# A change to a kernel

A Trainium2 kernel in raw Bass. Each change is traced through the code before it is run; then its result is given, and at the end why.

## The inputs

The reference program's inputs, by name, type and shape:

~~~text
x: float32 [32, 64, 1024]
itok_B_0_15: int32 [32]
L0_cond_weights: float32 [16, 64, 64]
L0_ffn_w: float32 [1024, 1024]
L0_ffn_b: float32 [1024]
L1_cond_weights: float32 [16, 64, 64]
L1_ffn_q_weight: int32 [1024, 1024]
L1_ffn_q_scale: float32 [16384]
L1_ffn_bias: float32 [1024]
L1_ffn_lora_A: float32 [8, 1024]
L1_ffn_lora_B: float32 [1024, 8]
~~~

## The kernel

This version passes the check below. Parts that the changes do not touch are left out, as marked.

~~~python
from contextlib import ExitStack
import numpy as np
import concourse.bass as bass
from concourse import mybir
F32 = mybir.dt.float32
F32R = mybir.dt.float32r
I32 = mybir.dt.int32
ALU = mybir.AluOpType
ACT = mybir.ActivationFunctionType
P = 128
BANK = 512
THRESHOLD = 0.05
LORA_SCALING = 32.0 / 8.0
NF4_LEVELS = [-1.0, -0.6961928009986877, -0.5250730514526367, -0.39491748809814453,
              -0.28444138169288635, -0.18477343022823334, -0.09105003625154495, 0.0,
              0.07958029955625534, 0.16093020141124725, 0.24611230194568634, 0.33791524171829224,
              0.44070982933044434, 0.5626170039176941, 0.7229568362236023, 1.0]
NF4_ZERO = 7
def line_through(a, level_a, b, level_b):
    f = np.float32
    want = (f(level_a), f(level_b))
    def near(v):
        up = down = f(v)
        yield up
        for _ in range(200):
            up, down = np.nextafter(up, f(9)), np.nextafter(down, f(-9))
            yield up
            yield down
# ... lines 29 to 33 left out
def nf4_lines():
    f = np.float32
    lv = [f(x) for x in NF4_LEVELS]
    z = NF4_ZERO
    def first_line(a, b):
        want = abs(lv[a]), abs(lv[b])
        middle = (float(want[1]) - float(want[0])) / (b - a)
        for i in range(-8, 9):
            slope = f(middle + i * float(np.spacing(f(abs(middle)))))
            offset = f(-a * float(slope))
            add = f(float(want[0]) - (a * float(slope) + float(offset)))
            if all(f(f(q * float(slope) + float(offset)) + add) == w for q, w in zip((a, b), want)):
                return (float(slope), float(offset)), float(add)
        raise ValueError("no such line")
    sides = []
    for way in (1, -1):
        line, add = first_line(z + way, z + 2 * way)
        lines = [line]
        for k in (3, 5, 7):
            a, b = z + way * k, z + way * (k + 1)
            lines.append(line_through(a, abs(lv[a]), b, abs(lv[b])) if b >= 0 else (-0.5, 1.0))
        sides.append((lines, add))
    for q in range(16):
        value = []
        for lines, add in sides:
            first, *others = (f(q * float(f(s)) + float(f(o))) for s, o in lines)
            value.append(max(f(first + f(add)), *others, f(0)))
        assert value[0] - value[1] == lv[q], q
    return sides
def build(nc, x, itok, mix0, w0, b0, mix1, q_weight, q_scale, b1, lora_a, lora_b, out):
    B, C, T = x.shape
    NCOND = mix0.shape[0]
    G = q_scale.shape[0] * 64 // T // T * (T // 64)
    R = lora_a.shape[0]
    NT = B * C // P
    KB = T // P
    NH = T // BANK
    HB = KB // NH
    ND = KB * NH
    GH = G // NH
    NL = 4
    NC = NL - 1
    LR = 2
    SP = 3
    QS = 3
    NM = 4
    LAST = 2 * NT - 1
    F = 4
    XS = 4
    WARM = 10
    SB = NT + 4
    NP = (2 * NT - SB) // 2
    assert C * 2 == P and NH == 2 and ND == NT and G == 16 and R == 8
    sides = nf4_lines()
    x_v = x.rearrange("(t s) c f -> t (s c) f", s=2)
    out_v = out.rearrange("(t s) c f -> t (s c) f", s=2)
    w0_v = w0.rearrange("(k p) o -> k p o", p=P)
    q_v = q_weight.rearrange("(h o p) (k i) -> h k p o i", h=NH, p=P, i=P)
    scale_v = q_scale.rearrange("(o p g) -> p o g", p=P, g=G)
    lora_b_v = lora_b.rearrange("(o p) r -> p o r", p=P)
    BOTH = (2, 4, 6)
    SIGNED = tuple(k for k in range(KB) if k not in BOTH)
    ABS = (0, 1, 3, 2, 5, 4, 7, 6)
    B11, B21, B22, B12, T1, T2, T3, T4 = range(8)
    PIECES = [(j + HB * (r // 2), (0, 1, 1, 0)[r]) for j in range(HB) for r in range(4)]
    BLOCK = (B11, B12, B22, B21)
    A12, A11, S1, S2, S3, S4, A22 = range(7)
    PRODUCTS = ((A12, B21, 0), (A11, B11, 1), (S1, T1, 2), (S2, T2, 3), (S3, T3, 0), (S4, B22, 1),
                (A22, T4, 2))
    NPR = len(PRODUCTS)
    U, V = range(2)
    TAKES = ((0, 0, 0), (1, 0, 0), (3, U, None), (2, V, None), (4, 1, 0), (4, 1, 1), (5, 0, 1), (6, 1, 0))
    NTK = len(TAKES)
    SUMS = ((U, 1, 0), (V, 1, 1), (V, 0, 1))
    W_ORDER = (T1, T2, B11, B21, B22, T3, B12)
    NTS = 12
    COMPLETE = ((T1, 3), (T3, 5), (T2, 6), (T4, 10))
    def share(total, m):
        m = min(m, NH * NT - 3)
        whole = 3 * NH * F + 10 * (NH * (NT - F) - 3)
        return total * (3 * min(m, NH * F) + 10 * max(0, m - NH * F)) // whole
    def sums_by(m):
        return NTS * HB * (m - NH * NT) // (NH * (SB - NT))
    def ready_in(d):
        return next(m for m in range(NH * NT) if share(2 * NC * ND, m + 1) >= 2 * NC * (d + 1))
    def turned_in(d):
        return max(NH * F, ready_in(d) + 2)
    def bank_of(q):
        if q >= NH * NT:
            return q % F
        return q % F if q < 2 * F else (q - 2 * F) % 3
    def had_bank(q):
        return max((p for p in range(q) if bank_of(p) == bank_of(q)), default=-1)
    with ExitStack() as ctx:
        def sb(name, shape, dt, until=ctx):
            return until.enter_context(nc.sbuf_tensor(name, shape, dt))
        def ps(name, shape):
            return ctx.enter_context(nc.psum_tensor(name, shape, F32))
        def sem(name):
            return ctx.enter_context(nc.semaphore(name))
        tok = sb("tok", [1, B], I32)
        b_raw = sb("b_raw", [P, KB, R], F32)
        X = sb("X", [P, XS, T], F32)
        hh = sb("hh", [P, 2, KB, P], F32R)
        hl = sb("hl", [P, 2, KB, P], F32R)
        ys = sb("ys", [P, F, BANK], F32)
        col_scale = sb("col_scale", [P, T], F32)
        bias = sb("bias", [P, T], F32)
        bias1 = sb("bias1", [P, T], F32)
        mix = sb("mix", [P, NM, P], F32)
        loraA = sb("loraA", [P, T], F32R)
        loraB = sb("loraB", [P, T], F32R)
        scales = sb("scales", [P, KB, G], F32)
        ident = sb("ident", [P, P], F32)
        ones = sb("ones", [P, P], F32)
        q_raw = sb("q_raw", [P, QS, HB, P], I32)
        side_p = sb("side_p", [P, SP, BANK], F32)
        side_n = sb("side_n", [P, BANK], F32)
        with ExitStack() as first_use:
            T0 = sb("T0", [P, NH, KB, BANK], F32R, first_use)
        W_T4 = sb("W_T4", [P, 2, HB, BANK], F32R)
        side_S1 = sb("side_S1", [P, 2, BANK], F32R)
        plain_sums = sb("plain_sums", [P, NH * KB - 2 * HB - 2, BANK], F32)
        with ExitStack() as first_use:
            x_first = sb("x_first", [P, F, T], F32, first_use)
        W01 = sb("W01", [P, NPR, 2, HB // 2, BANK], F32R)
        with ExitStack() as first_use:
            w_in = sb("w_in", [P, KB, T], F32, first_use)
            h23 = sb("h23", [P, 2, 2, KB, P], F32R, first_use)
            a_in = sb("a_in", [P, T], F32, first_use)
            b_wide = sb("b_wide", [P, KB, P], F32, first_use)
        W23 = sb("W23", [P, NPR, 2, HB // 2, BANK], F32R)
        def w1(part, c, j):
            if c == T4:
                return W_T4[:, part, j, :]
            return (W01, W23)[j // 2][:, W_ORDER.index(c), part, j % 2, :]
        def w_raw(k, n):
            return w_in[:, k, n * BANK:(n + 1) * BANK]
        a_raw = a_in[:, :]
        def high(g):
            if g in (2, 3):
                return h23[:, 0, g - 2, :, :]
            return hh[:, g % 2, :, :]
        def low(g):
            if g in (2, 3):
                return h23[:, 1, g - 2, :, :]
            return hl[:, g % 2, :, :]
        def x_of(g):
            if g < F:
                return x_first[:, g, :]
            return X[:, g % XS, :]
        def half(g, n):
            return x_of(g)[:, n * BANK:(n + 1) * BANK]
        def side(o, part):
            places = {A12: (0, 0), A11: (0, 1), S2: (1, 0), S3: (1, 1)}
            if o in places:
                buf, h = places[o]
                return (hh, hl)[part][:, buf, h * HB:(h + 1) * HB, :]
            if o == S1:
                at = side_S1[:, part, :]
            else:
                at = w1(part, B12, {S4: 0, A22: 2}[o])
            return at.rearrange("p (b c) -> p b c", b=HB)
        def plain(i):
            return plain_sums[:, i, :]
        xT = ps("xT", [P, NH, HB, P])
        acc = ps("acc", [P, F, BANK])
        spare = ps("spare", [P, 2, BANK])
        wT = acc[:, 3, :].rearrange("p (b c) -> p b c", b=HB)
        wT_flat = acc[:, 3, :]
        def turned(g, h):
            if g in (1, 3):
                return acc[:, 2 + h, :].rearrange("p (b c) -> p b c", b=HB)
            if g >= SB and g % 2:
                return spare[:, h, :].rearrange("p (b c) -> p b c", b=HB)
            return xT[:, h, :, :]
        def turned_flat(g, h):
            return turned(g, h).rearrange("p b c -> p (b c)")
        def flat(h):
            return xT[:, h, :, :].rearrange("p b c -> p (b c)")
# ... lines 214 to 216 left out
        s_spill = [sem(f"s_spill{t}") for t in range(F)]
# ... lines 218 to 232 left out
        s_acc = sem("s_acc")
# ... lines 234 to 256 left out
        s_loraB = sem("s_loraB")
        s_line = sem("s_line")
        s_max = sem("s_max")
        s_lev = sem("s_lev")
        s_wn = sem("s_wn")
        s_wT = sem("s_wT")
        s_Wh = sem("s_Wh")
        s_Wl = sem("s_Wl")
        s_res1 = sem("s_res1")
        s_T = sem("s_T")
        s_Th = sem("s_Th")
        def need(eng, s, v):
            if v > 0:
                eng.wait_ge(s, v)
        def bank_free(eng, q):
            left = had_bank(q)
            if left >= NH * NT:
                eng.wait_ge(s_res1, left - NH * NT + 1)
            elif left >= 0:
                eng.wait_ge(s_ys, left + 1)
        def tile_done(eng, t):
            eng.wait_ge(s_res0, F + t + 1 if t < F else NH * (t + 1))
        def t_plain(c):
            return plain({T1: 1, T3: 3, T2: 4, T4: 5}[c])
        def sum_of(i):
            return ys[:, i, :]
        def arrived(eng, g):
            if g < F:
                eng.wait_ge(s_x0[g], 16)
            else:
                eng.wait_ge(s_xin[g % XS], 16 * (g // XS))
        def left_count(g):
            return 16 * (g // XS + (1 if g >= SB + 2 * (NP - 1) else 0))
        def taken(p, a):
            return NTK * p + a + 1
        def load_condition(eng, g, s):
            table = mix1 if g >= NT else mix0
            c = eng.value_load(tok[0:1, 2 * (g % NT) + s:2 * (g % NT) + s + 1],
                               min_val=0, max_val=NCOND - 1)
            eng.dma_start(mix[s * C:(s + 1) * C, g % NM, s * C:(s + 1) * C],
                          table[bass.ds(c, 1)].rearrange("a c d -> c (a d)")
                          ).then_inc(s_mix[g % NM], 16)
        def load_weights(eng, k, n):
            eng.dma_start(w_raw(k, n), w0_v[k][:, n * BANK:(n + 1) * BANK]).then_inc(s_win[n * KB + k], 16)
        def last_of(tile, n=None):
            return max(a for a in range(NTK) if TAKES[a][1] == tile and TAKES[a][2] is not None
                       and n in (None, TAKES[a][2]))
        block = ctx.enter_context(nc.Block())
        @block.sync
        def _(sp):
            def load_x(g):
                if g < F:
                    sp.dma_start(x_of(g), x_v[g]).then_inc(s_x0[g], 16)
                    return
                if g // XS > 1:
                    sp.wait_ge(s_left[g % XS], left_count(g - XS))
                src = out_v[g - NT] if g >= NT else x_v[g]
                sp.dma_start(x_of(g), src).then_inc(s_xin[g % XS], 16)
            def load_mix(g):
                need(sp, s_xT, NH * (g - NM + 1))
                for s in range(2):
                    load_condition(sp, g, s)
            def load_q(d):
                k, n = PIECES[d]
                need(sp, s_line, 2 * NL * (d - QS + 1))
                sp.dma_start(q_raw[:, d % QS, :, :], q_v[n, k]).then_inc(s_qin[d % QS], 16)
            def spill(t):
                tile_done(sp, t)
                sp.dma_start(out_v[t], x_of(t)).then_inc(s_spill[t] if t < F else s_left[t % XS], 16)
            def store_one(g):
                sp.wait_ge(s_res1, NH * (g - NT + 1))
                sp.dma_start(out_v[g - NT], x_of(g)).then_inc(s_left[g % XS], 16)
            def store(p, tile):
                g = SB + 2 * p + tile
                sp.wait_ge(s_take, taken(p, last_of(tile)))
                sp.dma_start(out_v[g - NT], x_of(g)).then_inc(s_left[g % XS], 16)
            def store_half(p, tile, n):
                g = SB + 2 * p + tile
                sp.wait_ge(s_take, taken(p, last_of(tile, n)))
                sp.dma_start(out_v[g - NT][:, n * BANK:(n + 1) * BANK], half(g, n)
                             ).then_inc(s_left[g % XS], 16)
# ... lines 338 to 409 left out
            for t in range(F):
                sp.wait_ge(s_spill[t], 16)
            for k in range(XS):
                g = max(g for g in range(F, LAST + 1) if g % XS == k)
                sp.wait_ge(s_left[k], left_count(g))
        @block.gpsimd
        def _(pool):
            def add_bias(g):
                arrived(pool, g)
                pool.wait_ge(s_b1 if g >= NT else s_b0, 16)
                pool.wait_ge(s_xT, NH * (g + 1))
                pool.tensor_tensor(x_of(g), x_of(g), (bias1 if g >= NT else bias)[:, :], ALU.add
                                   ).then_inc(s_xb, 1)
            def result_half(q):
                t, n = q % F, q // F
                pool.wait_ge(s_xb, t + 1)
                pool.wait_ge(s_ys, q + 1)
                pool.tensor_tensor(half(t, n), half(t, n), ys[:, t, :], ALU.add).then_inc(s_res0, 1)
            def result(g):
                pool.wait_ge(s_xb, g + 1)
                pool.wait_ge(s_ys, NH * (g + 1))
                at = NH * g % F
                pool.tensor_tensor(x_of(g), x_of(g),
                                   ys[:, at:at + NH, :].rearrange("p a f -> p (a f)"), ALU.add
                                   ).then_inc(s_res0, NH)
            def sums(n, start, stop):
                cols = slice(n * BANK, (n + 1) * BANK)
                for j in range(start, stop):
                    pool.wait_ge(s_abs, n * KB + j + 1)
                    if j == 1:
                        pool.tensor_tensor(col_scale[:, cols], w_raw(ABS[0], n), w_raw(ABS[1], n),
                                           ALU.add).then_inc(s_sum, 1)
                    else:
                        pool.wait_ge(s_sum, n * (KB - 1) + j - 1)
                        pool.tensor_tensor(col_scale[:, cols], col_scale[:, cols],
                                           w_raw(ABS[j], n), ALU.add).then_inc(s_sum, 1)
            def weight(d):
                k, n = PIECES[d]
                lev = side_p[:, d % SP, :]
                pool.wait_ge(s_max, 2 * NC * (d + 1))
                pool.tensor_tensor(lev, lev, side_n[:, :], ALU.subtract).then_inc(s_lev, 1)
                pool.wait_ge(s_lev, d + 1)
                sc = scales[:, n * HB:(n + 1) * HB, 2 * k:2 * k + 2].unsqueeze(3).to_broadcast(
                    [P, HB, 2, P // 2])
                lev4 = lev.rearrange("p (o g i) -> p o g i", o=HB, g=2)
                pool.tensor_tensor(lev4, lev4, sc, ALU.mult).then_inc(s_wn, 1)
            def weights_of(m):
                for d in range(ND):
                    if ready_in(d) == m:
                        weight(d)
            def low_side(p, i):
                o = (S1, S2, S3, S4)[i - 1]
                pool.wait_ge(s_sideh, NPR * p + o + 1)
                pool.tensor_tensor(side(o, 1).rearrange("p b c -> p (b c)"), plain(i),
                                   side(o, 0).rearrange("p b c -> p (b c)").bitcast(F32), ALU.subtract
                                   ).then_inc(s_Sl, 1)
            def add_sum(p, i):
                which, tile, n = SUMS[i]
                pool.wait_ge(s_xb, SB + 2 * p + tile + 1)
                pool.wait_ge(s_take, taken(p, 2 + which))
                t = half(SB + 2 * p + tile, n)
                pool.tensor_tensor(t, t, sum_of(which), ALU.add).then_inc(s_sum2, 1)
            pool.memset(ident[:, :], 0.0).then_inc(s_zero, 1)
            pool.wait_ge(s_zero, 1)
# ... lines 474 to 519 left out
        def _(act):
            def high_x(g, h):
                act.wait_ge(s_xT, NH * g + h + 1)
                if g >= F and h == 0:
                    act.wait_ge(s_acc, F + g - 3 if g < F + 2 else NH * (g - 1))
                act.activation(high(g)[:, h * HB:(h + 1) * HB, :], turned(g, h), ACT.Copy
                               ).then_inc(s_hh, 1)
            def signs(n, k):
                i = n * KB + k
                act.wait_ge(s_win[i], 16)
                need(act, s_T0, i - 1)
                act.activation(spare[:, i % 2, :], w_raw(k, n), ACT.Sign).then_inc(s_sign, 1)
                act.wait_ge(s_sign, n * len(SIGNED) + SIGNED.index(k) + 1)
            def absolute(n, k):
                if k in BOTH:
                    act.wait_ge(s_T0, n * KB + k + 1)
                act.activation(w_raw(k, n), w_raw(k, n), ACT.Abs).then_inc(s_abs, 1)
            def colscale(n):
                act.wait_ge(s_colsum, n + 1)
                act.activation(col_scale[:, n * BANK:(n + 1) * BANK], flat(n), ACT.Copy,
                               scale=1.0 / T).then_inc(s_colscale, 1)
            def lines(start, stop):
                for u in range(start, stop):
                    d, number = divmod(u, 2 * NL)
                    sign, j = divmod(number, NL)
                    slope, offset = sides[sign][0][j]
                    if number == 0:
                        act.wait_ge(s_qin[d % QS], 16 * (d // QS + 1))
                    if j == 0 and sign == 0:
                        need(act, s_wT, d - SP + 1)
                        dst = side_p[:, d % SP, :]
                    elif j == 0:
                        need(act, s_lev, d)
                        dst = side_n[:, :]
                    else:
                        c = NC * sign + j - 1
                        need(act, s_max, 2 * NC * d + c - LR + 1)
                        if d == 0:
                            act.wait_ge(s_T0, NH * KB)
                        dst = spare[:, c % LR, :]
                    act.activation(dst, q_raw[:, d % QS, :, :].rearrange("p o i -> p (o i)"), ACT.Copy,
                                   scale=slope, bias=offset).then_inc(s_line, 1)
            def high_w(d):
                act.wait_ge(s_wT, d + 1)
                if d == 0:
                    act.wait_ge(s_acc, NH * F)
                act.activation(w1(0, BLOCK[d % 4], d // 4), wT_flat, ACT.Copy).then_inc(s_Wh, 1)
            def high_sums(start, stop):
                for u in range(start, stop):
                    j, step = divmod(u, NTS)
                    for c, at in COMPLETE:
                        if step + 1 == at:
                            act.wait_ge(s_T, u + 1)
                            if u + 1 == COMPLETE[0][1]:
                                for t in range(F):
                                    act.wait_ge(s_spill[t], 16)
                            act.activation(w1(0, c, j), t_plain(c), ACT.Copy).then_inc(s_Th, 1)
            def high_A(p, o, h):
                g = SB + 2 * p + (o == A22)
                act.wait_ge(s_xT, NH * g + h + 1)
                if p == 0:
                    act.wait_ge(s_acc, NH * SB if o == A22 else NH * (SB - 1))
                else:
                    act.wait_ge(s_prod, NPR * (p - 1) + o + 1)
                act.activation(side(o, 0), turned(g, h), ACT.Copy).then_inc(s_sideh, 1)
            def copy_A21(p):
                act.wait_ge(s_xT, NH * (SB + 2 * p + 1) + 1)
                if p == 0:
                    act.wait_ge(s_T, NTS * HB)
                else:
                    act.wait_ge(s_S, 4 * p)
                act.activation(plain(0), turned_flat(SB + 2 * p + 1, 0), ACT.Copy).then_inc(s_c21, 1)
            def high_S(p, i):
                o = (S1, S2, S3, S4)[i - 1]
                act.wait_ge(s_S, 4 * p + i)
                if p == 0:
                    act.wait_ge(s_acc, NH * SB)
                else:
                    act.wait_ge(s_prod, NPR * (p - 1) + o + 1)
                act.activation(side(o, 0).rearrange("p b c -> p (b c)"), plain(i), ACT.Copy
                               ).then_inc(s_sideh, 1)
            def copy_product(p):
                act.wait_ge(s_prod, NPR * p + 2)
                if p == 0:
                    act.wait_ge(s_res0, NH * NT)
                else:
                    act.wait_ge(s_take, taken(p - 1, 2))
                act.activation(sum_of(2), acc[:, PRODUCTS[1][2], :], ACT.Copy).then_inc(s_p1, 1)
            def left_A(p):
                high_A(p, A12, 1)
                high_A(p, A11, 0)
            def left_S(p):
                copy_A21(p)
                for i in range(1, 5):
                    high_S(p, i)
                high_A(p, A22, 1)
# ... lines 616 to 651 left out
            colscale(0)
            signs(1, 5)
            absolute(1, 5)
            absolute(1, 4)
            signs(1, 7)
            absolute(1, 7)
            absolute(1, 6)
            act.wait_ge(s_ain, 64)
            act.activation(loraA[:, :], a_raw, ACT.Copy).then_inc(s_ah, 1)
            per = 2 * NL * ND
            for g in range(SB):
                if g == 1:
                    colscale(1)
                if g == 2:
                    for h in range(NH):
                        act.wait_ge(s_bT, h + 1)
                        act.activation(loraB[:, h * BANK:(h + 1) * BANK], flat(h), ACT.Copy
                                       ).then_inc(s_loraB, 1)
                for m in (NH * g, NH * g + 1):
                    for d in range(ND):
                        if turned_in(d) == m - 1:
                            high_w(d)
                    if F <= g < SB - 1 and m % NH == 0:
                        high_x(g + 1, 0)
                        high_x(g + 1, 1)
                    elif m == NH * SB - 2:
                        left_A(0)
                    if g < NT:
                        lines(share(per, m), share(per, m + 1))
                    else:
                        high_sums(sums_by(m), sums_by(m + 1))
                    if m == NH * F - 2:
                        high_x(F, 0)
                        high_x(F, 1)
            left_S(0)
            for p in range(NP):
                copy_product(p)
                if p + 1 < NP:
                    left_A(p + 1)
                    left_S(p + 1)
        @block.vector
        def _(dve):
            def low_x(g, h):
                dve.wait_ge(s_hh, NH * g + h + 1)
                blocks = slice(h * HB, (h + 1) * HB)
                dve.tensor_tensor(low(g)[:, blocks, :], turned(g, h),
                                  high(g)[:, blocks, :].bitcast(F32), ALU.subtract
                                  ).then_inc(s_hl, 1)
            def ternary(n, k):
                i = n * KB + k
                if k in SIGNED:
                    dve.wait_ge(s_abs, n * KB + ABS.index(k) + 1)
                else:
                    dve.wait_ge(s_win[i], 16)
                    need(dve, s_T0, i - 1)
                    dve.tensor_scalar(spare[:, i % 2, :], w_raw(k, n), -THRESHOLD, None, ALU.is_le
                                      ).then_inc(s_neg, 1)
                    dve.wait_ge(s_neg, n * len(BOTH) + BOTH.index(k) + 1)
                dve.scalar_tensor_tensor(T0[:, n, k, :], w_raw(k, n), THRESHOLD, spare[:, i % 2, :],
                                         ALU.is_ge, ALU.mult if k in SIGNED else ALU.subtract
                                         ).then_inc(s_T0, 1)
            def leave_y(q):
                n = q // F if q < 2 * F else q % NH
                dve.wait_ge(s_acc, q + 1)
                if q >= NH * NT:
                    g = q // NH
# ... lines 718 to 723 left out
                dve.tensor_tensor(ys[:, q % F, :], acc[:, bank_of(q), :],
                                  col_scale[:, n * BANK:(n + 1) * BANK], ALU.mult).then_inc(s_ys, 1)
            def maxima(start, stop):
                for v in range(start, stop):
                    d, c = divmod(v, 2 * NC)
                    sign, j = divmod(c, NC)
                    dst = side_n[:, :] if sign else side_p[:, d % SP, :]
                    dve.wait_ge(s_line, 2 * NL * d + NL * sign + j + 2)
                    if j > 0:
                        dve.wait_ge(s_max, v)
                    if j == 0:
                        ins = dve.scalar_tensor_tensor(dst, dst, sides[sign][1], spare[:, c % LR, :],
                                                       ALU.add, ALU.max)
                    elif j == 1:
                        ins = dve.scalar_tensor_tensor(dst, dst, 0.0, spare[:, c % LR, :],
                                                       ALU.max, ALU.max)
                    else:
                        ins = dve.tensor_tensor(dst, dst, spare[:, c % LR, :], ALU.max)
                    ins.then_inc(s_max, 1)
            def low_w(d):
                at = (BLOCK[d % 4], d // 4)
                dve.wait_ge(s_Wh, d + 1)
                dve.tensor_tensor(w1(1, *at), wT_flat, w1(0, *at).bitcast(F32), ALU.subtract
                                  ).then_inc(s_Wl, 1)
            def sums_of_blocks(start, stop):
                for u in range(start, stop):
                    j, step = divmod(u, NTS)
                    def block(c, part):
                        return w1(part, c, j).bitcast(F32)
                    def combine(out, a, b, op, after):
                        dve.wait_ge(s_T, NTS * j + after) if j or after else None
                        dve.tensor_tensor(out, a, b, op).then_inc(s_T, 1)
                    def low_part(c):
                        dve.wait_ge(s_Th, 4 * j + 1 + [i for i, _ in COMPLETE].index(c))
                        dve.tensor_tensor(w1(1, c, j), t_plain(c), block(c, 0), ALU.subtract
                                          ).then_inc(s_T, 1)
                    if step == 0:
                        dve.wait_ge(s_Wl, 4 * (j + 1))
                        dve.wait_ge(s_acc, NH * NT)
                        combine(plain(0), block(B12, 0), block(B12, 1), ALU.add, 0)
                    elif step == 1:
                        combine(plain(1), plain(0), block(B11, 0), ALU.subtract, 1)
                    elif step == 2:
                        combine(plain(1), plain(1), block(B11, 1), ALU.subtract, 2)
                    elif step == 3:
                        combine(plain(2), block(B22, 0), block(B22, 1), ALU.add, 0)
                    elif step == 4:
                        combine(plain(3), plain(2), plain(0), ALU.subtract, 4)
                    elif step == 5:
                        combine(plain(4), plain(2), plain(1), ALU.subtract, 4)
                    elif step == 6:
                        low_part(T1)
                    elif step == 7:
                        combine(plain(5), block(B21, 0), plain(4), ALU.subtract, 6)
                    elif step == 8:
                        low_part(T3)
                    elif step == 9:
                        combine(plain(5), plain(5), block(B21, 1), ALU.add, 8)
                    elif step == 10:
                        low_part(T2)
                    else:
                        low_part(T4)
            def low_A(p, o, h):
                g = SB + 2 * p + (o == A22)
                dve.wait_ge(s_sideh, NPR * p + o + 1)
                dve.tensor_tensor(side(o, 1), turned(g, h), side(o, 0).bitcast(F32), ALU.subtract
                                  ).then_inc(s_Al, 1)
            def sum_S(p, i):
                g = SB + 2 * p
                if p > 0:
                    dve.wait_ge(s_Sl, 4 * (p - 1) + i)
                if i == 1:
                    dve.wait_ge(s_c21, p + 1)
                    dve.wait_ge(s_xT, NH * (g + 2))
                    ins = dve.tensor_tensor(plain(1), turned_flat(g + 1, 1), plain(0), ALU.add)
                if i == 2:
                    dve.wait_ge(s_S, 4 * p + 1)
                    ins = dve.tensor_tensor(plain(2), plain(1), turned_flat(g, 0), ALU.subtract)
                if i == 3:
                    ins = dve.tensor_tensor(plain(3), turned_flat(g, 0), plain(0), ALU.subtract)
                if i == 4:
                    dve.wait_ge(s_S, 4 * p + 2)
                    ins = dve.tensor_tensor(plain(4), turned_flat(g, 1), plain(2), ALU.subtract)
                ins.then_inc(s_S, 1)
            def take(p, a):
                i, tile, n = TAKES[a]
                dve.wait_ge(s_prod, NPR * p + i + 1)
                bank = acc[:, PRODUCTS[i][2], :]
                if i == 1:
# ... lines 813 to 830 left out
                t = half(SB + 2 * p + tile, n)
                dve.tensor_tensor(t, t, bank, ALU.add).then_inc(s_take, 1)
            for where, value in ((mix[:, :, :], 0.0), (b_wide[:, :, :], 0.0), (ones[:, :], 1.0),
                                 (a_raw, 0.0)):
# ... lines 835 to 865 left out
            for c in (32, 96):
                dve.tensor_tensor(b_wide[:, :, c:c + R], b_raw[:, :, :], b_wide[:, :, 0:R],
                                  ALU.subtract).then_inc(s_b4, 1)
            dve.wait_ge(s_ah, 1)
            dve.tensor_tensor(loraA[64:P, :], a_raw[64:P, :], loraA[64:P, :].bitcast(F32),
                              ALU.subtract).then_inc(s_al, 1)
            leave_y(2)
            per = 2 * NC * ND
            for g in range(SB):
                for m in (NH * g, NH * g + 1):
                    if g >= F:
                        leave_y(m - 1)
                    for d in range(ND):
                        if turned_in(d) == m - 1:
                            low_w(d)
                    if F <= g < SB - 1 and m % NH == 0:
                        low_x(g + 1, 0)
                        low_x(g + 1, 1)
                    elif m == NH * SB - 2:
                        low_A(0, A12, 1)
                        low_A(0, A11, 0)
                    if g < NT:
                        maxima(share(per, m), share(per, m + 1))
                    else:
                        sums_of_blocks(sums_by(m), sums_by(m + 1))
                    if m == NH * SB - 1:
                        for i in range(1, 5):
                            sum_S(0, i)
                    if m == NH * F - 2:
                        low_x(F, 0)
                        low_x(F, 1)
                    if g < F and m % NH == 0:
                        leave_y(F - 1 + g)
            leave_y(NH * SB - 1)
            low_A(0, A22, 1)
            for p in range(NP):
                for a in range(NTK):
                    take(p, a)
                    if p + 1 < NP and a == 5:
                        low_A(p + 1, A12, 1)
                        low_A(p + 1, A11, 0)
                    if p + 1 < NP and a == 6:
                        for i in range(1, 5):
                            sum_S(p + 1, i)
# ... lines 910 to 912 left out
        def _(pe):
            def mixed(g):
# ... lines 915 to 922 left out
                elif g == SB + 1:
                    pe.wait_ge(s_max, 2 * NC * ND)
                elif g > SB + 1:
                    p = (g - SB) // 2 - 1
# ... lines 927 to 933 left out
            def first(g, n, h):
# ... lines 935 to 945 left out
                if h == 1:
                    mm.then_inc(s_acc, 1)
            def main(g, n):
                q = NH * g + n
# ... lines 950 to 952 left out
                for k in range(KB):
                    if g < NT:
                        terms = [(high(g), T0[:, n, k, :]), (low(g), T0[:, n, k, :])]
                    else:
                        if g == NT:
                            pe.wait_ge(s_Wl, PIECES.index((k, n)) + 1)
                        c = ((B11, B12), (B21, B22))[k // HB][n]
                        wh, wl = w1(0, c, k % HB), w1(1, c, k % HB)
                        terms = [(high(g), wh), (low(g), wh), (high(g), wl)]
                    for j, (a, b) in enumerate(terms):
                        mm = pe.matmul(acc[:, bank_of(q), :], a[:, k, :], b,
                                       start=(k == 0 and j == 0),
                                       stop=(k == KB - 1 and j == len(terms) - 1))
                mm.then_inc(s_acc, 1)
            def left_ready(p, o):
                if o in (A12, A11, A22):
                    pe.wait_ge(s_Al, 3 * p + {A12: 1, A11: 2, A22: 3}[o])
                else:
                    pe.wait_ge(s_Sl, 4 * p + {S1: 1, S2: 2, S3: 3, S4: 4}[o])
            def right_ready(c):
                if c in (T1, T2, T3, T4):
                    pe.wait_ge(s_T, NTS * (HB - 1) + {T1: 7, T3: 9, T2: 11, T4: 12}[c])
            def bank_left(p, i):
                bank = PRODUCTS[i][2]
                had = [k for k in range(NPR) if PRODUCTS[k][2] == bank]
                before = [k for k in had if k < i]
                if before:
                    pe.wait_ge(s_take, taken(p, max(a for a in range(NTK) if TAKES[a][0] == before[-1])))
                elif p > 0:
                    pe.wait_ge(s_take, taken(p - 1, max(a for a in range(NTK) if TAKES[a][0] == had[-1])))
                else:
                    q = max(q for q in range(NH * SB) if bank_of(q) == bank)
                    pe.wait_ge(s_res1, q - NH * NT + 1)
            def product(p, i):
# ... lines 987 to 998 left out
            def column_sums(n):
                pe.wait_ge(s_sum, (n + 1) * (KB - 1))
                pe.wait_ge(s_fill, 3)
                pe.wait_ge(s_hl, NH * 3)
                pe.matmul(flat(n), ones[:, :], col_scale[:, n * BANK:(n + 1) * BANK],
                          start=True, stop=True).then_inc(s_colsum, 1)
            def turn_b():
                pe.wait_ge(s_ident, 1)
                pe.wait_ge(s_b4, 5)
                pe.wait_ge(s_colscale, NH)
                for o in range(KB):
                    mm = pe.transpose(xT[:, o // HB, o % HB, :], b_wide[:, o, :], ident[:, :])
                    if o % HB == HB - 1:
                        mm.then_inc(s_bT, 1)
            def turn_w(d):
                k, n = PIECES[d]
                pe.wait_ge(s_wn, d + 1)
                pe.wait_ge(s_ys, NH * F)
                need(pe, s_Wl, d)
                for j in range(HB):
                    pe.matmul(wT[:, j, :], side_p[:, d % SP, j * P:(j + 1) * P], ident[:, :],
                              is_transpose=True, start=(j == 0), stop=False)
                pe.matmul(wT_flat, loraA[:, k * P:(k + 1) * P], loraB[:, n * BANK:(n + 1) * BANK],
                          start=False, stop=True).then_inc(s_wT, 1)
            pe.wait_ge(s_ident, 1)
            for _ in range(WARM):
                pe.matmul(acc[:, 0, 0:P], ident[:, :], ident[:, :], start=True, stop=True)
            mixed(0)
            mixed(1)
# ... lines 1028 to 1064 left out
def kernel(**inputs):
# ... lines 1066 to 1073 left out
    for name in names:
        a = _np.ascontiguousarray(inputs[name])
        arrays[f"in_{name}"] = a
        args.append(nc.dram_tensor(f"in_{name}", a.shape, _mybir.dt.from_np(a.dtype),
                                   kind="ExternalInput").ap())
    shape = arrays["in_x"].shape
    args.append(nc.dram_tensor("out_0", shape, _mybir.dt.float32, kind="ExternalOutput").ap())
# ... lines 1081 to 1084 left out
~~~

## The check

Each version is built for the chip and then run in the instruction-level simulator with its race detector on. The run must end, and the outputs must be finite and agree with the reference within bounds. A version can fail by a data race, a semaphore race, a deadlock, NaN or inf, wrong values, a read of memory that it has not written, or a refusal by the build. The simulator fills memory that was never written with NaN and refuses most reads of bytes that still belong to an earlier tile.

## Change 1, to the kernel above

~~~diff
--- before.py
+++ after.py
@@ -81,7 +81,7 @@
     F = 4
     XS = 4
     WARM = 10
-    SB = NT + 4
+    SB = NT + 2
     NP = (2 * NT - SB) // 2
     assert C * 2 == P and NH == 2 and ND == NT and G == 16 and R == 8
     sides = nf4_lines()
@@ -105,15 +105,16 @@
     TAKES = ((0, 0, 0), (1, 0, 0), (3, U, None), (2, V, None), (4, 1, 0), (4, 1, 1), (5, 0, 1), (6, 1, 0))
     NTK = len(TAKES)
     SUMS = ((U, 1, 0), (V, 1, 1), (V, 0, 1))
-    W_ORDER = (T1, T2, B11, B21, B22, T3, B12)
-    NTS = 12
-    COMPLETE = ((T1, 3), (T3, 5), (T2, 6), (T4, 10))
+    W_ORDER = [(B11, 1), (B12, 1), (B21, 1), (B22, 1), (B11, 0), (B12, 0), (B21, 0), (B22, 0),
+               (T1, 0), (T1, 1), (T2, 0), (T2, 1), (T3, 0), (T3, 1)]
+    NTS = 6
+    SUMS_BY = (0, 8, 15, 21, NTS * HB + 1)
     def share(total, m):
         m = min(m, NH * NT - 3)
         whole = 3 * NH * F + 10 * (NH * (NT - F) - 3)
         return total * (3 * min(m, NH * F) + 10 * max(0, m - NH * F)) // whole
     def sums_by(m):
-        return NTS * HB * (m - NH * NT) // (NH * (SB - NT))
+        return SUMS_BY[m - NH * NT]
     def ready_in(d):
         return next(m for m in range(NH * NT) if share(2 * NC * ND, m + 1) >= 2 * NC * (d + 1))
     def turned_in(d):
@@ -151,22 +152,28 @@
         side_n = sb("side_n", [P, BANK], F32)
         with ExitStack() as first_use:
             T0 = sb("T0", [P, NH, KB, BANK], F32R, first_use)
+        with ExitStack() as second_use:
+            W_T4_sums = sb("W_T4_sums", [P, 2, HB, BANK], F32, second_use)
         W_T4 = sb("W_T4", [P, 2, HB, BANK], F32R)
         side_S1 = sb("side_S1", [P, 2, BANK], F32R)
         plain_sums = sb("plain_sums", [P, NH * KB - 2 * HB - 2, BANK], F32)
         with ExitStack() as first_use:
             x_first = sb("x_first", [P, F, T], F32, first_use)
-        W01 = sb("W01", [P, NPR, 2, HB // 2, BANK], F32R)
+        with ExitStack() as second_use:
+            W01_sums = sb("W01_sums", [P, 2 * NPR, 2, BANK], F32, second_use)
+        W01 = sb("W01", [P, 2 * NPR, 2, BANK], F32R)
         with ExitStack() as first_use:
             w_in = sb("w_in", [P, KB, T], F32, first_use)
             h23 = sb("h23", [P, 2, 2, KB, P], F32R, first_use)
             a_in = sb("a_in", [P, T], F32, first_use)
             b_wide = sb("b_wide", [P, KB, P], F32, first_use)
-        W23 = sb("W23", [P, NPR, 2, HB // 2, BANK], F32R)
+        with ExitStack() as second_use:
+            W23_sums = sb("W23_sums", [P, 2 * NPR, 2, BANK], F32, second_use)
+        W23 = sb("W23", [P, 2 * NPR, 2, BANK], F32R)
         def w1(part, c, j):
             if c == T4:
                 return W_T4[:, part, j, :]
-            return (W01, W23)[j // 2][:, W_ORDER.index(c), part, j % 2, :]
+            return (W01, W23)[j // 2][:, W_ORDER.index((c, j % 2)), part, :]
         def w_raw(k, n):
             return w_in[:, k, n * BANK:(n + 1) * BANK]
         a_raw = a_in[:, :]
@@ -263,8 +270,16 @@
         s_Wh = sem("s_Wh")
         s_Wl = sem("s_Wl")
         s_res1 = sem("s_res1")
-        s_T = sem("s_T")
-        s_Th = sem("s_Th")
+        s_asis = sem("s_asis")
+        s_T13 = sem("s_T13")
+        s_T13h = sem("s_T13h")
+        s_T13l = sem("s_T13l")
+        s_T2 = sem("s_T2")
+        s_T2h = sem("s_T2h")
+        s_T2l = sem("s_T2l")
+        s_T4 = sem("s_T4")
+        s_T4h = sem("s_T4h")
+        s_T4l = sem("s_T4l")
         def need(eng, s, v):
             if v > 0:
                 eng.wait_ge(s, v)
@@ -276,8 +291,10 @@
                 eng.wait_ge(s_ys, left + 1)
         def tile_done(eng, t):
             eng.wait_ge(s_res0, F + t + 1 if t < F else NH * (t + 1))
-        def t_plain(c):
-            return plain({T1: 1, T3: 3, T2: 4, T4: 5}[c])
+        def as_is(c, j):
+            if c == T4:
+                return W_T4_sums[:, 1, j, :]
+            return (W01_sums, W23_sums)[j // 2][:, W_ORDER.index((c, j % 2)), 1, :]
         def sum_of(i):
             return ys[:, i, :]
         def arrived(eng, g):
@@ -563,17 +580,25 @@
                 act.wait_ge(s_wT, d + 1)
                 if d == 0:
                     act.wait_ge(s_acc, NH * F)
+                if d == 4:
+                    for t in range(F):
+                        act.wait_ge(s_spill[t], 16)
                 act.activation(w1(0, BLOCK[d % 4], d // 4), wT_flat, ACT.Copy).then_inc(s_Wh, 1)
-            def high_sums(start, stop):
-                for u in range(start, stop):
-                    j, step = divmod(u, NTS)
-                    for c, at in COMPLETE:
-                        if step + 1 == at:
-                            act.wait_ge(s_T, u + 1)
-                            if u + 1 == COMPLETE[0][1]:
-                                for t in range(F):
-                                    act.wait_ge(s_spill[t], 16)
-                            act.activation(w1(0, c, j), t_plain(c), ACT.Copy).then_inc(s_Th, 1)
+            def keep_block(d):
+                j, r = divmod(d, 4)
+                act.activation(as_is((T2, T3)[r], j), wT_flat, ACT.Copy).then_inc(s_asis, 1)
+            def high_T13(d):
+                j, r = divmod(d, 4)
+                act.wait_ge(s_T13, 2 * j + r)
+                act.activation(w1(0, (T1, T3)[r - 1], j), wT_flat, ACT.Copy).then_inc(s_T13h, 1)
+            def high_T24(u):
+                j, step = divmod(u, NTS)
+                if step == 1:
+                    act.wait_ge(s_T2, 2 * (j + 1))
+                    act.activation(w1(0, T2, j), as_is(T2, j), ACT.Copy).then_inc(s_T2h, 1)
+                elif step == 5:
+                    act.wait_ge(s_T4, 2 * (j + 1))
+                    act.activation(w1(0, T4, j), as_is(T4, j), ACT.Copy).then_inc(s_T4h, 1)
             def high_A(p, o, h):
                 g = SB + 2 * p + (o == A22)
                 act.wait_ge(s_xT, NH * g + h + 1)
@@ -585,7 +610,7 @@
             def copy_A21(p):
                 act.wait_ge(s_xT, NH * (SB + 2 * p + 1) + 1)
                 if p == 0:
-                    act.wait_ge(s_T, NTS * HB)
+                    act.wait_ge(s_acc, NH * NT)
                 else:
                     act.wait_ge(s_S, 4 * p)
                 act.activation(plain(0), turned_flat(SB + 2 * p + 1, 0), ACT.Copy).then_inc(s_c21, 1)
@@ -671,15 +696,21 @@
                     for d in range(ND):
                         if turned_in(d) == m - 1:
                             high_w(d)
+                            if d % 4 < 2:
+                                keep_block(d)
                     if F <= g < SB - 1 and m % NH == 0:
                         high_x(g + 1, 0)
                         high_x(g + 1, 1)
                     elif m == NH * SB - 2:
                         left_A(0)
+                    for d in range(ND):
+                        if turned_in(d) == m - 1 and d % 4 in (1, 2):
+                            high_T13(d)
                     if g < NT:
                         lines(share(per, m), share(per, m + 1))
                     else:
-                        high_sums(sums_by(m), sums_by(m + 1))
+                        for u in range(sums_by(m), sums_by(m + 1)):
+                            high_T24(u)
                     if m == NH * F - 2:
                         high_x(F, 0)
                         high_x(F, 1)
@@ -745,44 +776,49 @@
                 dve.wait_ge(s_Wh, d + 1)
                 dve.tensor_tensor(w1(1, *at), wT_flat, w1(0, *at).bitcast(F32), ALU.subtract
                                   ).then_inc(s_Wl, 1)
-            def sums_of_blocks(start, stop):
-                for u in range(start, stop):
-                    j, step = divmod(u, NTS)
-                    def block(c, part):
-                        return w1(part, c, j).bitcast(F32)
-                    def combine(out, a, b, op, after):
-                        dve.wait_ge(s_T, NTS * j + after) if j or after else None
-                        dve.tensor_tensor(out, a, b, op).then_inc(s_T, 1)
-                    def low_part(c):
-                        dve.wait_ge(s_Th, 4 * j + 1 + [i for i, _ in COMPLETE].index(c))
-                        dve.tensor_tensor(w1(1, c, j), t_plain(c), block(c, 0), ALU.subtract
-                                          ).then_inc(s_T, 1)
-                    if step == 0:
-                        dve.wait_ge(s_Wl, 4 * (j + 1))
-                        dve.wait_ge(s_acc, NH * NT)
-                        combine(plain(0), block(B12, 0), block(B12, 1), ALU.add, 0)
-                    elif step == 1:
-                        combine(plain(1), plain(0), block(B11, 0), ALU.subtract, 1)
-                    elif step == 2:
-                        combine(plain(1), plain(1), block(B11, 1), ALU.subtract, 2)
-                    elif step == 3:
-                        combine(plain(2), block(B22, 0), block(B22, 1), ALU.add, 0)
-                    elif step == 4:
-                        combine(plain(3), plain(2), plain(0), ALU.subtract, 4)
-                    elif step == 5:
-                        combine(plain(4), plain(2), plain(1), ALU.subtract, 4)
-                    elif step == 6:
-                        low_part(T1)
-                    elif step == 7:
-                        combine(plain(5), block(B21, 0), plain(4), ALU.subtract, 6)
-                    elif step == 8:
-                        low_part(T3)
-                    elif step == 9:
-                        combine(plain(5), plain(5), block(B21, 1), ALU.add, 8)
-                    elif step == 10:
-                        low_part(T2)
-                    else:
-                        low_part(T4)
+            def sum_T13(d):
+                j, r = divmod(d, 4)
+                dve.wait_ge(s_asis, 2 * (j + 1))
+                dve.tensor_tensor(wT_flat, wT_flat, as_is((T2, T3)[r - 1], j), ALU.subtract
+                                  ).then_inc(s_T13, 1)
+            def low_T13(d):
+                j, r = divmod(d, 4)
+                c = (T1, T3)[r - 1]
+                dve.wait_ge(s_T13h, 2 * j + r)
+                dve.tensor_tensor(w1(1, c, j), wT_flat, w1(0, c, j).bitcast(F32), ALU.subtract
+                                  ).then_inc(s_T13l, 1)
+            def low_T4(j):
+                dve.wait_ge(s_T4h, j + 1)
+                dve.tensor_tensor(w1(1, T4, j), as_is(T4, j), w1(0, T4, j).bitcast(F32), ALU.subtract
+                                  ).then_inc(s_T4l, 1)
+            def sum_T24(u):
+                j, step = divmod(u, NTS)
+                if u == NTS * HB:
+                    low_T4(HB - 1)
+                elif step == 0:
+                    dve.wait_ge(s_T13l, 2 * (j + 1))
+                    dve.tensor_tensor(as_is(T2, j), as_is(T2, j), w1(0, T3, j).bitcast(F32), ALU.add
+                                      ).then_inc(s_T2, 1)
+                elif step == 1:
+                    dve.wait_ge(s_T2, 2 * j + 1)
+                    dve.tensor_tensor(as_is(T2, j), as_is(T2, j), w1(1, T3, j).bitcast(F32), ALU.add
+                                      ).then_inc(s_T2, 1)
+                elif step == 2 and j > 0:
+                    low_T4(j - 1)
+                elif step == 3:
+                    dve.wait_ge(s_T2, 2 * (j + 1))
+                    dve.wait_ge(s_Wl, 4 * (j + 1))
+                    dve.wait_ge(s_acc, NH * NT)
+                    dve.tensor_tensor(as_is(T4, j), w1(0, B21, j).bitcast(F32), as_is(T2, j), ALU.subtract
+                                      ).then_inc(s_T4, 1)
+                elif step == 4:
+                    dve.wait_ge(s_T2h, j + 1)
+                    dve.tensor_tensor(w1(1, T2, j), as_is(T2, j), w1(0, T2, j).bitcast(F32), ALU.subtract
+                                      ).then_inc(s_T2l, 1)
+                elif step == 5:
+                    dve.wait_ge(s_T4, 2 * j + 1)
+                    dve.tensor_tensor(as_is(T4, j), as_is(T4, j), w1(1, B21, j).bitcast(F32), ALU.add
+                                      ).then_inc(s_T4, 1)
             def low_A(p, o, h):
                 g = SB + 2 * p + (o == A22)
                 dve.wait_ge(s_sideh, NPR * p + o + 1)
@@ -878,16 +914,22 @@
                     for d in range(ND):
                         if turned_in(d) == m - 1:
                             low_w(d)
+                            if d % 4 in (1, 2):
+                                sum_T13(d)
                     if F <= g < SB - 1 and m % NH == 0:
                         low_x(g + 1, 0)
                         low_x(g + 1, 1)
                     elif m == NH * SB - 2:
                         low_A(0, A12, 1)
                         low_A(0, A11, 0)
+                    for d in range(ND):
+                        if turned_in(d) == m - 1 and d % 4 in (1, 2):
+                            low_T13(d)
                     if g < NT:
                         maxima(share(per, m), share(per, m + 1))
                     else:
-                        sums_of_blocks(sums_by(m), sums_by(m + 1))
+                        for u in range(sums_by(m), sums_by(m + 1)):
+                            sum_T24(u)
                     if m == NH * SB - 1:
                         for i in range(1, 5):
                             sum_S(0, i)
@@ -970,8 +1012,12 @@
                 else:
                     pe.wait_ge(s_Sl, 4 * p + {S1: 1, S2: 2, S3: 3, S4: 4}[o])
             def right_ready(c):
-                if c in (T1, T2, T3, T4):
-                    pe.wait_ge(s_T, NTS * (HB - 1) + {T1: 7, T3: 9, T2: 11, T4: 12}[c])
+                if c in (T1, T3):
+                    pe.wait_ge(s_T13l, 2 * HB)
+                elif c == T2:
+                    pe.wait_ge(s_T2l, HB)
+                elif c == T4:
+                    pe.wait_ge(s_T4l, HB)
             def bank_left(p, i):
                 bank = PRODUCTS[i][2]
                 had = [k for k in range(NPR) if PRODUCTS[k][2] == bank]
@@ -1015,6 +1061,10 @@
                 pe.wait_ge(s_wn, d + 1)
                 pe.wait_ge(s_ys, NH * F)
                 need(pe, s_Wl, d)
+                if d % 4 == 1:
+                    pe.wait_ge(s_asis, 2 * (d // 4) + 1)
+                elif d % 4 in (2, 3):
+                    pe.wait_ge(s_T13l, 2 * (d // 4) + d % 4 - 1)
                 for j in range(HB):
                     pe.matmul(wT[:, j, :], side_p[:, d % SP, j * P:(j + 1) * P], ident[:, :],
                               is_transpose=True, start=(j == 0), stop=False)
~~~

### Trace

**Step 1. Hunks in order.**
- `SB = NT + 2`; `NP` follows.
- `W_ORDER` becomes 14 (block, parity) pairs; `NTS = 6`; `SUMS_BY` table; `COMPLETE` goes.
- F32 aliases `W_T4_sums`, `W01_sums`, `W23_sums`; `w1` reindexed.
- `s_T`, `s_Th` replaced by ten semaphores; `as_is` replaces `t_plain`.
- Scalar: spill waits move to `high_w(4)`; `keep_block`, `high_T13`, `high_T24`; `copy_A21(0)` waits `s_acc`.
- Vector: `sum_T13` (in place in PSUM bank 3), `low_T13`, `low_T4`, `sum_T24`.
- Tensor: `right_ready` and `turn_w` waits.

**Step 2. Constants.** KB = 8, NH = 2, HB = 4, and ND = NT = 16. SB = 18, NP = 7, and the loop covers m = 0..35. `sums_by` is asked for m = 32..36, indices 0..4 of (0, 8, 15, 21, 25), in range. Index u = 24 is only the last `low_T4(3)` on Vector; on Scalar it gives j = 4, step 0, which does nothing.

**Step 3. Space and aliases.** Old W01 was 7·2·2·2 KiB = 56 KiB; the new shape 14·2·2 KiB is also 56 KiB. Each alias has its final buffer's size and is released first, so the total is unchanged. `W_T4` 16 + `side_S1` 4 + `plain_sums` 12 = 32 KiB, exactly T0. `x_first` (16 KiB) lies under W01 entries 0..3, the B blocks of j = 1, first written at d = 4. The spill waits stand before `high_w(4)`, and `low_w(4)` follows through `s_Wh`. In W23, entries 0..7 cover `w_in`, 8..11 `h23`, 12 `a_in`, 13 `b_wide`. The first write there is at d = 8, long after `act.wait_ge(s_acc, NH * F)` at d = 0; `loraA` and `loraB`, made from the last two, are already operands of `turn_w(0)`.

**Step 4. Can two d's fall in one m, so that `high_w(d+1)` blocks `high_T13(d)`?** `whole` = 24 + 210 = 234. `ready_in` for d = 0..15 is 4, 8, 9, 11, 12, 14, 15, 17, 18, 20, 21, 23, 24, 26, 27, 28. `turned_in` is therefore 8, 10, 11, 13, 14, 16, 17, 19, 20, 22, 23, 25, 26, 28, 29, 30. All differ, so each m handles at most one d.

**Step 5. Bank 3, trip d = 0, 1, 2, 3.** `turn_w(1)` waits `s_Wl` ≥ 1 and `s_asis` ≥ 1, so both readers of block 0 are done. At d = 1 `sum_T13` waits `s_asis` ≥ 2, so Scalar's `keep_block(1)` has read before the in-place write; `high_w(1)` finished before `low_w(1)`. `high_T13(1)` waits `s_T13` ≥ 1, `low_T13(1)` waits `s_T13h` ≥ 1, and `turn_w(2)` waits `s_T13l` ≥ 1. `turn_w(3)` waits 2. `turn_w(4)` needs only `s_Wl` ≥ 4, since r = 3 adds no reader. Last group: d = 13 needs 7, d = 14 needs 7 on `s_T13l`, d = 15 needs 8. Each count is met by exactly that producer.

**Step 6. Is `keep_block(d)` ordered with `low_w(d)`?** Both read bank 3. `low_w` waits only `s_Wh`, which Scalar raises just before issuing `keep_block`. No line orders the two reads. No bytes are written in that window, so no value can change by ordering alone; but the Trainium skill's PSUM page counts reads against reads of one bank and quadrant as a collision on silicon. Whether the race detector counts a read pair is not shown. This remains an open risk.

**Step 7. Algebra and names.** `as_is(T2)` holds B11 (r = 0) and `as_is(T3)` holds B12 (r = 1). r = 1 gives T1 = B12 − B11, r = 2 gives T3 = B22 − B12. Then T2 = B11 + T3 high + T3 low = B22 − T1, and T4 = B21 − T2, as in the old steps. The low slot of T3 is overwritten by `low_T13` only after `sum_T13(2)` read it, via `s_T13` and `s_T13h`. The final low parts are written through F32R `w1`, in the bytes the products use.

**Step 8. `sum_T24`, j = 0, then middle and last.** Step 0 waits `s_T13l` ≥ 2; step 1 waits `s_T2` ≥ 1; Scalar waits 2. Step 3 waits `s_acc` ≥ 32 before writing T0's old bytes, and step 4 overwrites T2 only after `s_T2h`. Step 5 waits `s_T4` ≥ 1, and Scalar's high waits 2. `low_T4(0)` at u = 8 waits `s_T4h` ≥ 1, raised at Scalar's u = 5 in m = 32. At m = 34 both engines do the left sides before u = 15..20. `low_T4(2)` at u = 20 needs Scalar's u = 17. In m = 35 Scalar's u = 23 needs `s_T4` = 8 from Vector's u = 23, then u = 24 closes. No cycle.

**Step 9. Operand rules.** `sum_T13` has one PSUM input and one SBUF input and writes fp32 to PSUM, which Vector may do. `sum_T24` uses SBUF only. The next transpose begins the bank with `start=(j == 0)`, as every earlier one did, and a Vector write leaves the written bits alone, by the PSUM page.

**Step 10. Removed waits.** `copy_A21(0)` formerly waited for the block sums because they used `plain`; those uses are gone, and `s_acc` ≥ 32 protects T0. Later `plain` writes follow `s_c21`. S4 and A22 overlay B12 and wait `s_acc` ≥ 36; no block sum reads the high and low parts of B12 any more. `right_ready` asks 8, 4, 4, the full counts.

**Step 11. New waits that could close a cycle.** `high_w(4)` at m = 15 waits for the four spills. Their inputs are the first eight results, but the sync order is left out. `turn_w(15)` at m = 30 needs `low_T13(14)`, which follows `low_x(16)` on Vector at m = 30; that needs `mixed(16)` issued earlier on Tensor. That order is left out too, so neither is a finding.

**Step 12. Fewer prefix tiles.** q = 32..35 take banks 0, 1, 2, 3. Bank 3's last weight use is covered because `main(16, n)` waits `s_Wl` through all 16 pieces before q = 35. `bank_left(0)` then asks `s_res1` of 1..4, reached by `leave_y(35)`. SB stays even, so `turned` still alternates correctly.

**Step 13. Weighing.** No certain fault appears in the printed lines. The riskiest new access is the in-place write of `wT_flat`, closed by `dve.wait_ge(s_asis, 2 * (j + 1))` and by the `s_T13l` wait in `turn_w`. The concurrent reads of step 6 and the unseen orders of step 11 are the remaining doubts. The forecast is a pass.

Verdict before the run: it passes the check (chance of passing: 64 in 100).

### Result

The version failed with a data race.

~~~text
PsumBankConflict: PSUM bank conflict (core 0): DVE READ(acc) and the earlier Activation READ(acc) both use PSUM bank 5, partitions 0-31, and nothing orders them: the earlier instruction is Activation instruction #68 and engine DVE is only synchronized with Activation instructions through #67.
Prior Instruction I-1727 : ACT Activation out=[dt.float32@W01_sums_set+10752:[[14336, 128], [1, 512]]] in=[dt.float32@acc_set+1536:[[2048, 128], [1, 512]], 0, 1, 0] func=ActivationFunctionType.Copy  update:S[s_asis]++1
Current Instruction I-2441 : DVE TensorTensor wait:S[s_Wh]>=1 out=[dt.float32r@W01_set+4608:[[14336, 128], [1, 512]]] in=[dt.float32@acc_set+1536:[[2048, 128], [1, 512]], dt.float32@W01_set+4096:[[14336, 128], [1, 512]]] op=AluOpType.subtract  update:S[s_Wl]++1
~~~

## Trying a fix

Step 6 left this pair open. Vector's low_w (I-2441, waiting s_Wh ≥ 1) reads bank 5, the physical bank of acc[:, 3], while Activation #68, keep_block(0) raising s_asis, reads it. The order reaches only #67, high_w(0). A repair must make low_w wait for keep_block when d % 4 is 0 or 1.

~~~diff
--- before.py
+++ after.py
@@ -775,4 +775,6 @@
                 at = (BLOCK[d % 4], d // 4)
                 dve.wait_ge(s_Wh, d + 1)
+                if d % 4 < 2:
+                    dve.wait_ge(s_asis, 2 * (d // 4) + d % 4 + 1)
                 dve.tensor_tensor(w1(1, *at), wT_flat, w1(0, *at).bitcast(F32), ALU.subtract
                                   ).then_inc(s_Wl, 1)
~~~

The wait asks 1, 2, 3, 4, up to 8 at d = 0, 1, 4, 5, up to 13, exactly the increment of `keep_block(d)`. Scalar issues that copy directly after `high_w(d)`, so no cycle is added. The later bank 3 reads are already chained by `s_T13`, `s_T13h` and `s_T13l`. What remains is the Tensor order in the left-out lines around `turn_w` and `mixed`, and the moved spill waits; either could hide a deadlock, so a pass is likely but not sure. Chance of passing: 77 in 100.

The patched version deadlocked.

~~~text
DeadlockException: Deadlock detected!
simulate(): machine quiescent with 12 timeline(s) still parked — deadlock:
  Core 0: ACT waits for DVE, DVE waits for ACT.
  Core 0: ACT is stuck at I-1760 (Activation, kernel.py:593): s_T13 (Sem185) is 0 and must be >= 1. DVE I-2483 (TensorTensor, kernel.py:784) would add 1, but comes 5 instructions after I-2474, where DVE is stuck; 7 more instructions would add to it.
  Core 0: DVE is stuck at I-2474 (TensorScalarPtr, kernel.py:766): s_line (Sem176) is 29 and must be >= 30. ACT I-1762 (Activation, kernel.py:577) would add 1, but comes 1 instruction after I-1760, where ACT is stuck; 98 more instructions would add to it.
  Core 0: SP is stuck at I-332 (DMACopy, kernel.py:339): s_line (Sem176) is 29 and must be >= 32. ACT I-1762 (Activation, kernel.py:577) would add 1, but comes 1 instruction after I-1760, where ACT is stuck; 98 mor
~~~

### A second try, on top of the first

The bank conflict is gone; it had hidden a deadlock. In m = 10 Scalar ends at `share(128, 11)` = 128·54 // 234 = 29 lines and Vector at `share(96, 11)` = 22 maxima. The last, v = 21 (d = 3, c = 3), waits `s_line` ≥ 24 + 4 + 2 = 30. Line 30 belongs to Scalar's m = 11, now behind `high_T13(1)`, the stuck I-1760, whose `s_T13` comes from `sum_T13(1)`, behind that maximum. The added `high_T13(d)` ahead of `lines` set it off; the two roundings differ by one line. SP's wait for 32 is a consequence. A repair must supply that line before the trip. From m = 9 on, the shortfall, where there is one (m = 11, 14, 20, 22), is always one, so one line more before each such slot suffices and keeps the order of the trips.

~~~diff
--- before.py
+++ after.py
@@ -577,4 +577,7 @@
                     act.activation(dst, q_raw[:, d % QS, :, :].rearrange("p o i -> p (o i)"), ACT.Copy,
                                    scale=slope, bias=offset).then_inc(s_line, 1)
+            def lines_by(m):
+                total = 2 * NL * ND
+                return min(total, share(total, m) + (1 if m > NH * F else 0))
             def high_w(d):
                 act.wait_ge(s_wT, d + 1)
@@ -708,5 +711,5 @@
                             high_T13(d)
                     if g < NT:
-                        lines(share(per, m), share(per, m + 1))
+                        lines(lines_by(m), lines_by(m + 1))
                     else:
                         for u in range(sums_by(m), sums_by(m + 1)):
~~~

Before m = 11 Scalar now issues 30 lines, so v = 21 completes. The reverse waits hold: line 30 needs `s_max` ≥ 20 of 22, and the tightest later ones need one maximum fewer than Vector has issued. The ranges stay contiguous and end at 128. The risks are the left-out orders: `turn_w(15)` at m = 30 against `mixed(16)`, the spill waits at m = 15, and races in later trips that this stop hid. Chance of passing: 73 in 100.

The patched version passed the check.

The run confirms that both faults are gone in the simulator; the patched version was not run on a chip. The race is cured at the price of Vector's overlap with the keep. The wait makes those on `s_asis` in `sum_T13` and `turn_w` redundant. `lines_by` runs one line ahead from m = 9 to 28, though among the four shortfalls only m = 11 meets a `high_T13`. No run tested that hunk without the first. The first try looked for a remaining deadlock only in the left-out lines and the moved spill waits; the one that the run met stood in the printed loops. That the order of the left-out Tensor lines closes no cycle rests on the passing run, not on a reading.

## Why change 1 failed

The deciding rule is the PSUM page's: two engines that access one bank and quadrant at the same time collide, a ScalarE read with a VectorE read included. The page reports error 1004 and wrong data for overlapping reads, so a chip would likely be harmed too (not run).

In the original kernel the wait on `s_Wh` sufficed, since `high_w(d)` was Scalar's only read of that block in the bank.

The second fault rests on another rule. Each engine issues in order, so a wait is met only if the instruction that raises the count does not stand behind a wait on the waiting engine's own later work. Before the change Scalar met no wait on Vector's work of m = 11 ahead of its next `lines`. Vector could therefore stand one line short at the end of m = 10, and Scalar would still supply it.

The trace in hindsight. Step 6 reached the exact pair and found no line that orders the two reads. It then went wrong in one sentence: "No value can change by ordering alone" contradicts the page it cites, by which colliding readers mostly get wrong data. Whether the race detector counts a read pair was not shown before the run; the message shows that it does.

By the printed lines the same gap stood at all eight d with `d % 4 < 2`, so Step 13's "No certain fault appears in the printed lines" was false, and it should have ranked this pair first instead of calling it a remaining doubt.

Step 5 counted the waits of the tensor engine and of `sum_T13` correctly, but these protect later accesses to the bank, not the earlier `low_w` read. The recounted piece schedule and the aliases of Steps 3 and 4 hold.

Steps 11 and 13 also missed the cycle in the printed lines, which the run after the first try then showed. Step 4 had the slots of the trips; what was missing was to set the two `share` counts before each of them against the `s_line` wait of the last maximum. In the patched version `lines_by(11)` is 30, which removes this cycle.

To carry over. When a change adds a second reader of a PSUM bank on one engine, check that the other engine's wait covers that read as well: by the PSUM page two reads by different engines on one bank and quadrant collide when they overlap in time. An increment raised by the instruction before the added read does not cover it. When a change puts a wait ahead of a loop that feeds another engine, count what that engine still needs from the loop before it can raise the awaited count.
